# A change to a kernel

A Trainium2 kernel in raw Bass. Each change is traced through the code before it is run; then its result is given, and at the end why.

## The inputs

From the reference program:

~~~python
kernel_name = 'mk_macaron_d2_jaxref_r8_6a3c23'
~~~

The reference program's inputs, by name, type and shape:

~~~text
L0_attn_hidden_states: float32 [1, 1024, 512]
L0_attn_Wq: float32 [512, 4096]
L0_attn_bq: float32 [4096]
L0_attn_Wk: float32 [512, 4096]
L0_attn_bk: float32 [4096]
L0_attn_Wv: float32 [512, 4096]
L0_attn_bv: float32 [4096]
L0_attn_Wo: float32 [4096, 512]
L0_attn_bo: float32 [512]
L0_attn_gq: float32 [4096]
L0_attn_gk: float32 [4096]
L0_ffn_w12: float32 [1024, 512]
L0_ffn_b12: float32 [1024]
L0_ffn_w3: float32 [512, 512]
L0_ffn_b3: float32 [512]
L1_attn_Wq: float32 [4096, 512]
L1_attn_bq: float32 [4096]
L1_attn_Wk: float32 [1024, 512]
L1_attn_bk: float32 [1024]
L1_attn_Wv: float32 [1024, 512]
L1_attn_bv: float32 [1024]
L1_attn_Wo: float32 [512, 4096]
L1_attn_M: float32 [8, 128, 128]
L1_attn_z: float32 [8, 128]
L1_ffn_w_gate: float32 [1376, 512]
L1_ffn_w_up: float32 [1376, 512]
L1_ffn_w_down: float32 [512, 1376]
~~~

## The kernel

This version passes the check below. Parts that the changes do not touch are left out, as marked.

~~~python
from contextlib import ExitStack
import concourse.bass as bass
from concourse import mybir
F32 = mybir.dt.float32
F32R = mybir.dt.float32r
ALU = mybir.AluOpType
ACT = mybir.ActivationFunctionType
AX = mybir.AxisListType
P = 128
TOK = 1024
DM = 512
NT = TOK // P
# ... lines 13 to 108 left out
class Prefetch:
# ... lines 110 to 126 left out
    def load(self, sp):
        self.load_first(sp)
        if self.second is not None:
            self.load_second(sp)
        if self.third is not None:
# ... lines 132 to 175 left out
class LayerNorm:
# ... lines 177 to 247 left out
    def scalar(self, act, k):
        self.high(act, k)
        self.root(act, k)
        if self.keep is not None:
# ... lines 252 to 287 left out
    def transposed(self, pe, t):
        pe.wait_ge(self.s_xn, t + 1)
        wait(pe, self.s_lo if self.keep is None else self.s_kept, t + 1 - len(self.banks))
# ... lines 291 to 315 left out
def product(nc, out, pairs, start=True, stop=True, more=False):
    terms = []
    for (sh, sl), (mh, ml) in pairs:
        terms.append((sh, mh))
        if ml is not None:
            terms.append((sh, ml))
        if sl is not None:
# ... lines 323 to 1148 left out
                wait(pe, c_done[C11], g * QUADS + j)
                times(A_BANK, j, A12, B21).then_inc(p2_done, 1)
            def values_unit(g, u):
                s = slice(u * P, (u + 1) * P)
                if u < BODY:
                    wait(pe, v_lo_done, g * KB)
                if not is_first(g) or u >= EARLY:
                    wait(pe, v_res_done, g * UNITS + u - (1 if u < 2 else 2))
                product(nc, values_bank(g, u), [
                    ((xT.hi[:, k, s], xT.lo[:, k, s]), (values.hi[:, k, :], values.lo[:, k, :])) for k in range(KB)])\
                    .then_inc(v_done, FIRST + 1 if is_first(g) and u == FIRST else 1)
            def sums():
                pe.wait_ge(acc_done, LAST * 4)
                for a in range(2):
                    for t in range(NT):
                        last = nc.tensor.matmul(SUMS_BANK[:, a * NT + t:a * NT + t + 1],
                                                acc[a][:, t * P:(t + 1) * P], ones[:, 0:1], start=True, stop=True)
                last.then_inc(sums_done, 1)
            def first_scores():
                pe.wait_ge(q_in, 32)
                pe.wait_ge(k0_lo_done, 1)
                for t in range(AHEAD):
                    s = slice(t * P, (t + 1) * P)
                    for n in range(NH):
                        m = slice(n * HALF, (n + 1) * HALF)
                        last = product(nc, core.ps[t][:, m], [((core.q0[0][:, s], core.q0[1][:, s]),
                                                               (core.first.hi[:, m], core.first.lo[:, m]))])
                    last.then_inc(scores_done, 1)
            def spread():
                pe.wait_ge(diag_done, 1)
                for th in range(NH):
                    last = nc.tensor.matmul(core.bank(th), ones[:], diag[:, 4 * th:4 * th + 4, :],
                                            start=True, stop=True)
                last.then_inc(spread_done, 1)
            for u in range(FIRST, EARLY - WITHIN):
                values_unit(0, u)
            def body(g):
                for j in range(QUADS):
                    c = g * QUADS + j
                    pe.wait_ge(blocks_lo, c + 1)
                    wait(pe, c_done[C21], c - 1)
                    times(e_bank(j), j, A11, B11).then_inc(p1_done, 1)
                    second(g, j)
                    if j > 0:
                        if is_first(g) and j == 1:
                            pe.wait_ge(t_lo_done, 4)
                        fourth(g, j - 1)
                    elif not is_first(g):
                        values_unit(g - 1, BODY)
                    else:
                        for u in range(EARLY - WITHIN, EARLY):
                            values_unit(0, u)
                        pe.wait_ge(t_lo_done, 2)
                    pe.wait_ge(early_lo, c + 1)
                    pe.wait_ge(p1_kept, c + 1)
                    times(e_bank(j), j, S2, T2, more=True).then_inc(p6_done, 1)
                    if j > 0:
                        third(g, j - 1)
                    wait(pe, c_done[C12], c - 1)
                    if is_first(g) and j < FIRST:
                        pe.wait_ge(v_res_done, j + 1)
                    times(d_bank(j), j, S1, T1).then_inc(p5_done, 1)
                    if j == 0 and not is_first(g):
                        values_unit(g - 1, BODY + 1)
                    if is_first(g) and j == 0:
                        pe.wait_ge(t_lo_done, 3)
                    pe.wait_ge(u2_kept, c + 1)
                    times(e_bank(j), j, S3, T3, more=True).then_inc(p7_done, 1)
                for u in tail_units(g):
                    values_unit(g, u)
                    if u == tail_units(g)[0]:
                        fourth(g, QUADS - 1)
                        third(g, QUADS - 1)
                    if is_last(g) and u == AT_SUMS:
                        sums()
                    if is_last(g) and u == AT_SPREAD:
                        spread()
                    if is_last(g) and u == UNITS - 2:
                        first_scores()
            groups(pe, body)
# ... lines 1229 to 1235 stand in the diff
    STEPS = HEADS * NT
    with ExitStack() as ctx:
        def sb(name, shape, dt=F32):
            return ctx.enter_context(nc.sbuf_tensor(f"at_{name}", shape, dt))
        def sem(name):
            return core.semaphore(f"at_{name}")
        def pair(name, shape):
            return [(sb(f"{name}{i}_hi", shape, F32R), sb(f"{name}{i}_lo", shape, F32R)) for i in range(2)]
        k_raw, v_raw = core.k_raw, sb("v_raw", [P, NT, HD])
        o_raw = sb("o_raw", [P, DM])
        kn = core.kn
        k2 = [(core.ln.hi[:, 2 * i, :], core.ln.hi[:, 2 * i + 1, :]) for i in range(2)]
        q2 = [tuple(part[:] for part in core.q0), (core.ln.lo[:, 0, :], core.ln.lo[:, 1, :])]
        v2 = [tuple(core.ln.lo[:, k, :].rearrange("p (t d) -> p t d", d=HD) for k in (2, 3)),
              tuple(sb(n, [P, NT, HD], F32R)[:] for n in ("v_hi", "v_lo"))]
        o2 = pair("o", [P, DM])
        pT2 = pair("pT", [P, NT, HALF])
        y2 = pair("y", [P, HALF])
        probs = [core.acc[:, i, :] for i in range(2)] + [sb(f"probs{i}", [P, TOK])[:] for i in range(2, 4)]
        maxes, nbias, sums, rsums = core.maxes, core.nbias, core.sums, core.rsums
        k_in, v_in, o_in = (sem(f"{n}_in") for n in ("k", "v", "o"))
        q_in = [sem(f"q{i}_in") for i in range(2)]
        kn_done = sem("kn_done")
        k_hi, k_lo, v_hi, v_lo, o_hi, o_lo = (
            sem(f"{n}_done") for n in ("k_hi", "k_lo", "v_hi", "v_lo", "o_hi", "o_lo"))
        s_scores, s_max, s_bias, s_exp, s_rsum = (
            sem(n) for n in ("scores_done", "max_done", "bias_done", "exp_done", "rsum_done"))
        s_T, s_pT_hi, s_pT_lo = sem("transposed"), sem("pT_hi_done"), sem("pT_lo_done")
        s_pv, s_y_hi, s_y_lo = sem("pv_done"), sem("y_hi_done"), sem("y_lo_done")
        s_wo, s_added = sem("wo_done"), sem("added")
        last_var, last_corr, last_rstd = (sem(n) for n in ("last_var_done", "last_corr_done", "last_rstd_done"))
        prefetch = Prefetch(core, ctx, "at", following)
        ln = LayerNorm(core, ctx, "at", (2, 3, 4, 5), prefetch, ahead, sign=-1.0)
        block = core.open_block(ctx)
        rk, rq = core.rk[:], core.rq
        T_BANKS, PV_BANK, WO_BANK = core.ps[2], 6, 7
        def scores(l):
            return core.ps[l % 2]
        def steps(eng, step):
            for l in range(BODY):
                step(0, l)
            with eng.Fori(1, STEPS // BODY - 1) as i:
                for l in range(BODY):
                    step(i, l)
            for l in range(BODY):
                step(STEPS // BODY - 1, l)
            for l in range(WO_LAG):
                step(STEPS // BODY, l)
        def exists(i, l, lag=0):
            return not isinstance(i, int) or 0 <= BODY * i + l - lag < STEPS
        def made_ahead(i, l):
            return isinstance(i, int) and i == 0 and l < AHEAD
        def count(i, l):
            return AHEAD + 1 if isinstance(i, int) and i == 0 and l == AHEAD else 1
        def last_heads(i):
            return isinstance(i, int) and i == STEPS // BODY - 1
        def final(i, l):
            k = BODY * i + l - WO_LAG - (HEADS - 1) * NT if isinstance(i, int) else -1
            return k if k >= 0 else None
        def lagging(i, l, lag):
            m = (l - lag) % BODY
            return (BODY // 4 * i + (l - lag) // 4), (m // 4) % 2, m // NT, m % 4
        def next_head(i, l):
            h = 2 * i + l // NT + 1
            return h, (l // NT + 1) % 2, not isinstance(h, int) or h < HEADS
        @block.sync
        def _(sp):
            def load(dst, src, h, arrived):
                sp.dma_start(dst, src[bass.ds(h, 1)].rearrange("a p n -> p (a n)")).then_inc(arrived, 16)
            def head(h, hp):
                if not isinstance(h, int) or h >= 1:
                    wait(sp, kn_done, h - 1)
                    load(k_raw[:], scratch["k"], h, k_in)
                    wait(sp, s_scores, (h - 1) * NT)
                    for part, n in zip(q2[hp], ("q_hi", "q_lo")):
                        load(part.bitcast(F32), scratch[n], h, q_in[hp])
                wait(sp, v_lo, h)
                wait(sp, v_hi, h)
                load(v_raw[:].rearrange("p t d -> p (t d)"), scratch["v_flat"], h, v_in)
                wait(sp, o_lo, h)
                wait(sp, o_hi, h)
                load(o_raw[:], ins["Wo"], h, o_in)
            head(0, 0)
            sp.wait_ge(core.tail_stored, 2 * 16)
            head(1, 1)
            with sp.Fori(1, HEADS // 2) as i:
                for hp in range(2):
                    head(2 * i + hp, hp)
            prefetch.load(sp)
        @block.gpsimd
        def _(pool):
            def part_lo(dst, a, b, done, count, arrived):
                pool.wait_ge(arrived, count)
                nc.gpsimd.tensor_tensor(dst, a, b, ALU.subtract).then_inc(done, 1)
            def k_norm(h):
                pool.wait_ge(k_in, h * 16)
                wait(pool, k_hi, h - 1)
                nc.gpsimd.tensor_tensor(kn[:], k_raw[:], rk, ALU.mult).then_inc(kn_done, 1)
            def k_part(h, hp):
                part_lo(k2[hp][1], kn[:], k2[hp][0], k_lo, h, k_hi)
            def v_part(h, hp):
                part_lo(v2[hp][1], v_raw[:], v2[hp][0], v_lo, h + 1, v_hi)
            def step(i, l):
                h, hp, there = next_head(i, l)
                if l % NT == 0 and there:
                    k_norm(h)
                if l % NT == 1 and there:
                    k_part(h, hp)
                if l % NT == 7 and there:
                    v_part(h, hp)
                if l == 0 and isinstance(i, int) and i == 0:
                    v_part(0, 0)
                if l % NT == 5 and exists(i, l):
                    hh, par = 2 * i + l // NT, l // NT
                    part_lo(o2[par][1][:], o_raw[:], o2[par][0][:], o_lo, hh + 1, o_hi)
                if last_heads(i) and l == 12:
                    prefetch.low(pool, nc.gpsimd)
                if final(i, l) is not None:
                    ln.newton(pool, final(i, l))
                    if final(i, l) < NT - 1:
                        ln.variance(pool, final(i, l))
            steps(pool, step)
        @block.scalar
        def _(act):
            def k_split(h, hp):
                wait(act, kn_done, h)
                wait(act, s_scores, (h - 1) * NT)
                nc.scalar.activation(k2[hp][0], kn[:], ACT.Copy).then_inc(k_hi, 1)
            def v_part(h, hp):
                act.wait_ge(v_in, (h + 1) * 16)
                wait(act, s_pv, 2 * h - 2)
                nc.scalar.activation(v2[hp][0], v_raw[:], ACT.Copy).then_inc(v_hi, 1)
            def y_high(i, l):
                J, jp, _, _ = lagging(i, l, OUT_LAG)
                act.wait_ge(s_pv, J + 1)
                wait(act, s_wo, 4 * (J - 1))
                nc.scalar.activation(y2[jp][0][:], core.bank(PV_BANK), ACT.Copy).then_inc(s_y_hi, 1)
            def step(i, l):
                p = BODY * i + l
                if l % 4 == OUT_LAG % 4 and exists(i, l, OUT_LAG) and final(i, l) is None:
                    y_high(i, l)
                if final(i, l) == Y_AT - 1:
                    y_high(i, l + 1)
                if exists(i, l, T_LAG):
                    q = p - T_LAG
                    J, jp, _, w = lagging(i, l, T_LAG)
                    for b in range(2):
                        act.wait_ge(s_T, 2 * q + b + 1)
                        if w == 0 and b == 0:
                            wait(act, s_pv, J - 1)
                        nc.scalar.activation(
                            pT2[jp][0][:, 4 * b:4 * b + 4, w * P:(w + 1) * P],
                            T_BANKS[:, b * HALF:(b + 1) * HALF].rearrange("p (k n) -> p k n", k=4),
                            ACT.Copy).then_inc(s_pT_hi, 1)
                if exists(i, l) and not made_ahead(i, l):
                    act.wait_ge(s_bias, p + 1)
                    wait(act, s_T, 2 * (p - 4) + 2)
                    nc.scalar.activation(probs[l % 4], scores(l)[:], ACT.Exp, bias=nbias[:, l % 4:l % 4 + 1],
                                         scale=rq[:, l % NT:l % NT + 1], accum_out=sums[:, l % 4:l % 4 + 1])\
                        .then_inc(s_exp, count(i, l))
                h, hp, there = next_head(i, l)
                first = isinstance(i, int) and i == 0
                if l == FIRST_V and first:
                    v_part(0, 0)
                if l == (FIRST_K if first and l < NT else l // NT * NT + 1) and there:
                    k_split(h, hp)
                if l % NT == 7 and there:
                    v_part(h, hp)
                if l % NT == 5 and exists(i, l):
                    hh, par = 2 * i + l // NT, l // NT
                    act.wait_ge(o_in, (hh + 1) * 16)
                    wait(act, s_wo, (hh - 1) * NT)
                    nc.scalar.activation(o2[par][0][:], o_raw[:], ACT.Copy).then_inc(o_hi, 1)
                if last_heads(i) and l == 12:
                    prefetch.high(act)
                k = final(i, l)
                if k is not None:
                    last_head(k)
            def last_head(k):
                if k == Y_AT - 1:
                    ln.root(act, k)
                if k >= 1:
                    ln.high(act, k + 1)
                    ln.scaled(act, k - 1)
                if k < NT - 1:
                    if k != Y_AT - 1:
                        ln.root(act, k)
                    ln.centred(act, k)
            steps(act, step)
            act.wait_ge(last_var, 1)
            nc.scalar.activation(ln.sd[:, NT - 1:NT], ln.var[:, NT - 1:NT], ACT.Sqrt).then_inc(ln.s_sd, 1)
            ln.centred(act, NT - 1)
            ln.high(act, NT + 1)
            ln.scaled(act, NT - 1, last_rstd, 1)
            ln.high(act, NT + 2)
            nc.scalar.preload_act_table(ACT.Sigmoid)
        @block.vector
        def _(v):
            def step(i, l):
                p = BODY * i + l
                if l % 4 == OUT_LAG % 4 and exists(i, l, OUT_LAG):
                    J, jp, _, _ = lagging(i, l, OUT_LAG)
                    v.wait_ge(s_y_hi, J + 1)
                    nc.vector.tensor_tensor(y2[jp][1][:], core.bank(PV_BANK), y2[jp][0][:], ALU.subtract)\
                        .then_inc(s_y_lo, 1)
                if exists(i, l) and not made_ahead(i, l):
                    v.wait_ge(s_scores, p + 1)
                    nc.vector.reduce_max(maxes[:, l % 4:l % 4 + 1], scores(l)[:], AX.X).then_inc(s_max, count(i, l))
                    v.wait_ge(s_max, p + 1)
                    nc.vector.tensor_scalar(nbias[:, l % 4:l % 4 + 1], maxes[:, l % 4:l % 4 + 1],
                                            rq[:, l % NT:l % NT + 1], -1.0, ALU.mult, ALU.mult)\
                        .then_inc(s_bias, count(i, l))
                if exists(i, l, T_LAG):
                    q = p - T_LAG
                    _, jp, _, w = lagging(i, l, T_LAG)
                    for b in range(2):
                        v.wait_ge(s_pT_hi, 2 * q + b + 1)
                        out = (slice(None), slice(4 * b, 4 * b + 4), slice(w * P, (w + 1) * P))
                        nc.vector.tensor_tensor(
                            pT2[jp][1][out], T_BANKS[:, b * HALF:(b + 1) * HALF].rearrange("p (k n) -> p k n", k=4),
                            pT2[jp][0][out], ALU.subtract).then_inc(s_pT_lo, 1)
                if exists(i, l):
                    if not made_ahead(i, l):
                        v.wait_ge(s_exp, p + 1)
                    nc.vector.reciprocal(rsums[:, l:l + 1], sums[:, l % 4:l % 4 + 1]).then_inc(s_rsum, 1)
                if exists(i, l, WO_LAG):
                    _, jp, _, w = lagging(i, l, WO_LAG)
                    tile, c = jp * 4 + w, (l - WO_LAG) % BODY
                    v.wait_ge(s_wo, p - WO_LAG + 1)
                    v.wait_ge(s_rsum, p - WO_LAG + 1)
                    wait(v, s_added, p - WO_LAG)
                    nc.vector.scalar_tensor_tensor(out=x[:, tile, :], in0=core.bank(WO_BANK), scalar=rsums[:, c:c + 1],
                                                   in1=x[:, tile, :], op0=ALU.mult, op1=ALU.add)\
                        .then_inc(s_added, 1)
                    if final(i, l) is not None:
# ... lines 1471 to 1477 stand in the diff
                v.wait_ge(ln.s_aggr, NT)
                nc.vector.tensor_scalar(ln.var[:, c], ln.meanvar[:, c, 1], LN_EPS, None, ALU.add)\
                    .then_inc(last_var, 1)
                ln.low(v, NT - 3)
                ln.vector_first(v, NT)
                v.wait_ge(ln.s_r0, NT)
                nc.vector.tensor_tensor(ln.corr[:, c], ln.var[:, c], ln.r0[:, c], ALU.mult).then_inc(last_corr, 1)
                v.wait_ge(last_corr, 1)
                nc.vector.scalar_tensor_tensor(out=ln.corr[:, c], in0=ln.corr[:, c], scalar=0.5, in1=ln.r0[:, c],
                                               op0=ALU.mult, op1=ALU.mult).then_inc(last_corr, 1)
                v.wait_ge(last_corr, 2)
                nc.vector.scalar_tensor_tensor(out=ln.rstd[:, c], in0=ln.corr[:, c], scalar=-1.5, in1=ln.r0[:, c],
                                               op0=ALU.add, op1=ALU.mult).then_inc(last_rstd, 1)
            steps(v, step)
            last_factor()
            for t in (NT - 2, NT - 1):
                ln.low(v, t)
        @block.tensor
        def _(pe):
            def step(i, l):
                p = BODY * i + l
                if exists(i, l) and not made_ahead(i, l):
                    qt, hp = l % NT, l // NT
                    (qh, ql), (kh, kl) = q2[hp], k2[hp]
                    if isinstance(i, int) and 2 * i + hp == 0:
                        kh, kl = core.first.hi, core.first.lo
                    elif qt == 0:
                        pe.wait_ge(k_hi, 2 * i + hp)
                        pe.wait_ge(k_lo, 2 * i + hp)
                    if qt == 0:
                        wait(pe, q_in[hp], 32 * (i + hp))
                    if not made_ahead(i, l - 2):
                        wait(pe, s_exp, p - 1)
                    s = slice(qt * P, (qt + 1) * P)
                    for n in range(NH):
                        m = slice(n * HALF, (n + 1) * HALF)
                        last = product(nc, scores(l)[:, m], [((qh[:, s], ql[:, s]), (kh[:, m], kl[:, m]))])
                    last.then_inc(s_scores, count(i, l))
                if exists(i, l, T_LAG):
                    q = p - T_LAG
                    if not made_ahead(i, l - T_LAG):
                        pe.wait_ge(s_exp, q + 1)
                    for b in range(2):
                        wait(pe, s_pT_lo, 2 * (q - 1) + b + 1)
                        for k in range(4 * b, 4 * b + 4):
                            last = nc.tensor.transpose(T_BANKS[:, k * P:(k + 1) * P],
                                                       probs[(l - T_LAG) % 4][:, k * P:(k + 1) * P], core.ident[:])
                        last.then_inc(s_T, 1)
                if exists(i, l, WO_LAG):
                    J, jp, hp, w = lagging(i, l, WO_LAG)
                    if w == 0:
                        pe.wait_ge(s_y_lo, J + 1)
                        if jp == 0:
                            pe.wait_ge(o_lo, 2 * i + (l - WO_LAG) // NT + 1)
                    wait(pe, s_added, p - WO_LAG)
                    s = slice(w * P, (w + 1) * P)
                    product(nc, core.bank(WO_BANK), [((y2[jp][0][:, s], y2[jp][1][:, s]),
                                                      (o2[hp][0][:], o2[hp][1][:]))]).then_inc(s_wo, 1)
                if exists(i, l, PV_LAG):
                    J, jp, hp, c = lagging(i, l, PV_LAG)
                    if c == 0:
                        pe.wait_ge(s_pT_lo, 8 * J + 8)
                        wait(pe, s_y_lo, J)
                        if jp == 0:
                            pe.wait_ge(v_lo, 2 * i + (l - PV_LAG) // NT + 1)
                    terms = []
                    for k in (2 * c, 2 * c + 1):
                        (vh, vl), (ph, pl) = v2[hp], pT2[jp]
                        terms += [(vh, ph, k), (vh, pl, k), (vl, ph, k)]
                    for n, (a, b, k) in enumerate(terms):
                        last = nc.tensor.matmul(core.bank(PV_BANK), a[:, k, :], b[:, k, :], start=(c == 0 and n == 0),
                                                stop=(c == 3 and n == len(terms) - 1))
                    if c == 3:
                        last.then_inc(s_pv, 1)
                k = final(i, l)
                if k is not None and k >= 2:
                    pe.wait_ge(s_exp, STEPS)
                    ln.transposed(pe, k - 2)
            steps(pe, step)
            ln.first_part(pe, 0, 0, KB)
# ... lines 1558 to 1603 left out
def ffn1_block(core, ins, tag, following=None, ahead=None, out=None):
    nc = core.nc
    x, xT = core.x, core.ln
    with ExitStack() as ctx:
# ... lines 1608 to 1611 left out
        prefetch = Prefetch(core, ctx, tag, following) if out is None else None
        ln = LayerNorm(core, ctx, tag, (4, 5, 2, 3), prefetch, ahead, sign=-1.0) if out is None else None
# ... lines 1614 to 1640 left out
        def _(sp):
# ... lines 1642 to 1647 left out
            if out is None:
# ... lines 1649 to 1668 left out
        def _(act):
# ... lines 1670 to 1687 left out
            if out is None:
# ... lines 1689 to 2119 left out
~~~

## The check

Each version is built for the chip and then run in the instruction-level simulator with its race detector on. The run must end, and the outputs must be finite and agree with the reference within bounds. A version can fail by a data race, a semaphore race, a deadlock, NaN or inf, wrong values, a read of memory that it has not written, or a refusal by the build. The simulator fills memory that was never written with NaN and refuses most reads of bytes that still belong to an earlier tile. The race detector takes semaphore waits and drains, with what follows from them, as order. Queue order serves between TensorE's matmuls and transposes, except in the row-tile case below; on another engine it does not order a compute instruction's write after an earlier compute instruction's read, whatever the distance. It also counts as data races, when nothing orders them, two engines on one PSUM bank and 32-partition quadrant, reads included; two matmuls from different row tiles of one tiling mode into one bank and quadrant; and two Pool instructions in which different Q7 cores both read or both write the same 16 partitions, the cores being counted from each operand's start partition. A wait on an engine's compute instruction covers its earlier compute instructions. Most reads of SBUF or PSUM bytes last written under another tensor's name are refused, padding included.

## Change 1, to the kernel above

~~~diff
--- before.py
+++ after.py
@@ -1229,7 +1229,7 @@
 def attention_block(core, ins, scratch, following, ahead):
     nc = core.nc
     x = core.x
-    T_LAG, PV_LAG, OUT_LAG, WO_LAG = 2, 6, 10, 11
+    T_LAG, PV_LAG, OUT_LAG, WO_LAG = 2, 6, 10, 10
     FIRST_V, FIRST_K = 3, 5
     Y_AT = NT // NH + OUT_LAG - WO_LAG
     BODY = 2 * NT
@@ -1471,7 +1471,7 @@
                         v.wait_ge(s_added, STEPS - NT + final(i, l) + 1)
                         ln.vector_first(v, final(i, l))
                         ln.moments(v, final(i, l))
-                        if Y_AT <= final(i, l):
+                        if final(i, l) >= 3:
                             ln.low(v, final(i, l) - 3)
             def last_factor():
                 c = slice(NT - 1, NT)
~~~

### Trace

1. The diff, in order.
   - Hunk 1: `WO_LAG` 11 to 10. It moves the output-projection matmul into `WO_BANK` (PE) and the `scalar_tensor_tensor` into `x` (vector), and changes `range(WO_LAG)` in `steps`, `final`, the column `c` of `rsums`, and `Y_AT = NT // NH + OUT_LAG - WO_LAG`. Semaphores touched include `s_wo`, `s_added`, `s_rsum`, `s_y_hi`, `s_y_lo`, `s_pv`, `o_lo`.
   - Hunk 2: the guard of `ln.low(v, final(i, l) - 3)` becomes the literal `final(i, l) >= 3`.

2. Constants. TOK = 1024, so NT = 8 and BODY = 16. `rearrange("p (k n) -> p k n", k=4)` over HALF against `w * P:(w + 1) * P` gives HALF = 512, and two halves cover a 1024-wide score row, so NH = 2. `Y_AT` was 4 + 10 - 11 = 3 and is now 4. With N = STEPS // BODY, HEADS = 2N, as `next_head` also counts two heads per body.

3. Steady state: can the projection run in the same step as the y split? For group J, the PV matmul with c == 3 issues at step 4J+9 and increments `s_pv` to J+1. At step 4J+10 the scalar engine runs `y_high` (`act.wait_ge(s_pv, J + 1)`), the vector runs y_lo first in its step, and PE's WO with w == 0 waits `pe.wait_ge(s_y_lo, J + 1)`. Before that wait PE needs only s_exp p-1 and the s_pT_lo of step p-1. Vector step p-1 ends on s_wo p-10, which PE step p-1 gives. First trip, p = 10: J = 0, s_pv 1, y_hi 1, y_lo 1, then WO. The steady order closes.

4. Buffers in steady state. `o_lo` at l = 10 waits 2i+1, made at l = 5; at l = 2 it waits 2i, made at l = 13 of the body before. WO_BANK is guarded by `wait(pe, s_added, p - WO_LAG)`. `rsums` column c = (l-10)%16 is read at step p-6 before the reciprocal of step p rewrites it; the vector wait `s_added` at step p-5 asks for p-15, which covers that read. y2 of J-2 is read by WO up to index 4(J-1)-1, and `wait(act, s_wo, 4 * (J - 1))` covers it. These close.

5. Tail length. `for l in range(WO_LAG)` now gives l = 0..9 with i = N. The last WO index is 16N+9-10 = 16N-1, the final step, so no projection is lost. y splits in the tail belong at l = 2 (J = 4N + (2-10)//4 = 4N-2) and l = 6 (J = 4N-1).

6. `final`: k = 16i + l - 10 - (HEADS-1)·8 = 16(i-N) + l - 2. For i = N it is l-2, so k = 0 at l = 2 and k = 7 at l = 9. For i = N-1 it is at most -3, hence None. Before the change k was l-3, so l = 2 gave None.

7. Does the scalar engine still issue both tail splits? The regular call is `if l % 4 == OUT_LAG % 4 and exists(i, l, OUT_LAG) and final(i, l) is None`. At i = N, l = 2, l%4 = 2 matches and the index exists, but `final` is now 0, so the call is skipped. The other call, `if final(i, l) == Y_AT - 1: y_high(i, l + 1)`, fires at k = 3, l = 5, and issues J = 4N-1 only. At l = 1, k is None and cannot equal 3. So `y_high` for J = 4N-2 is issued nowhere. In the old code it came through the regular call at l = 2.

8. Consequence in numbers. After body N-1 the y_high calls issued are J = 0..4N-3, so s_y_hi can reach 4N-2. In tail step 2 the vector has no such `final` guard: it waits `v.wait_ge(s_y_hi, J + 1)` = 4N-1. PE at l = 2 has w = 0, J = 4N-2 and waits s_y_lo 4N-1, which only that vector instruction would give. The missing increment could come only from the y_high at l = 5, whose wait is s_pv 4N.

9. Could that late call release the cycle? s_pv 4N is posted by PE's PV with c == 3 at index 16N-1, step l = 5. PE stands at WO in l = 2, and within a step WO precedes PV, so s_pv stays at 4N-1. Even if the unseen bodies of `ln.root` and `ln.centred` let the scalar engine reach l = 5, it stops there. PE waits on vector, vector on scalar, scalar on PE.

10. Hunk 2: k ≥ 3 is the same range the old `Y_AT` gave, and with the new value 4 the old guard would have dropped `ln.low(v, 0)`. The literal keeps tiles 0..4, then `ln.low(v, NT - 3)` and the last two follow. It is sound on its own.

11. Weighing. Steps 3 and 4 show no earlier race in the shortened lag. The skipped `y_high` for J = 4N-2 leaves a three-engine cycle in tail step 2, independent of timing and of HEADS. The forecast is a deadlock.

Verdict before the run: it deadlocks (chance of passing: 3 in 100).

### Result

The version deadlocked.

~~~text
DeadlockException: Deadlock detected!
simulate(): machine quiescent with 20 timeline(s) still parked — deadlock:
  core 0 I-4224: parked on SemWait { wait: SyncWait { sync_type: semaphore, id: 123, ant_name: Some("at_ln_aggr_done"), wait_mode: sem_ge_imm, wait_value: Some(1), wait_reg: None }, receive_overhead_ns: 35 }
  core 0 I-4913: parked on SemWait { wait: SyncWait { sync_type: semaphore, id: 122, ant_name: Some("at_ln_var_done"), wait_mode: sem_ge_imm, wait_value: Some(1), wait_reg: None }, receive_overhead_ns: 8 }
[cut]
~~~

## Trying a fix

Steps 7 to 9 name this fault: no y_high for J = 4N-2. Parked waits at_ln_aggr_done >= 1 and at_ln_var_done >= 1 fit an unfinished tile 0; the other 18 are cut. The guard must skip only the split brought forward, final(i, l) == Y_AT.

~~~diff
--- before.py
+++ after.py
@@ -1373,5 +1373,5 @@
             def step(i, l):
                 p = BODY * i + l
-                if l % 4 == OUT_LAG % 4 and exists(i, l, OUT_LAG) and final(i, l) is None:
+                if l % 4 == OUT_LAG % 4 and exists(i, l, OUT_LAG) and final(i, l) != Y_AT:
                     y_high(i, l)
                 if final(i, l) == Y_AT - 1:
~~~

At tail l = 2, final is 0, so J = 4N-2 is split; its s_pv count 4N-1 comes from PE at l = 1. At l = 6 final is 4 = Y_AT, and the split from l = 5 stays the only one. s_y_hi then reaches exactly 4N. The risk lies in the hidden LayerNorm bodies, whose work now starts one step earlier beside the last y split; the printed waits still order it, so a pass is likely. Chance of passing: 88 in 100.

The patched version passed the check.

The run confirms that restoring the split for J = 4N-2 ends the deadlock, with no race and right values; the patched version was not run on a chip. The patch cures the fault, adds no wait and gives up no part of the change. Tying the two parked waits to tile 0 rested partly on left-out `LayerNorm` lines, and so did the statement that the printed waits order the LayerNorm work. No run tested the literal guard of hunk 2 alone, and the printed code shows no other place to mend.

## Why change 1 failed

The deciding rule comes from the code: a wait whose increment is missing, or can come only from an instruction behind the wait, cannot be met. Before the change `final` was l - 3 in the tail, still None at l = 2, so the guard let that split through. A chip would hang too (not run); the Trainium skill, in "Debugging Trainium Hangs", names unsatisfiable semaphore waits as a cause of hangs.

The trace in hindsight. Step 7 decided it, and step 8 put numbers to it. The last link of the cycle in steps 9 and 11, scalar on PE, is likely not the one that formed. Step 9 allowed for unseen `ln.root` and `ln.centred`; the parked waits suggest that the scalar engine stopped there earlier, at k = 0. It would then wait for tile 0's statistics, which the vector gives only after its `s_y_hi` wait, so the cycle closes without PE and the deadlock stands. The patched version keeps the shorter lag and the literal guard, and its pass supports steps 3 to 5 and 10 in the simulator.

To carry over. When a pipeline lag shrinks, recompute the derived tail index at every step of the epilogue and check that each guard keyed to it still issues every producer once, here each `y_high` that a `s_y_hi` wait counts.
